# A change to a kernel

A Trainium2 kernel in raw Bass. Each change is traced through the code before it is run; then its result is given, and at the end why.

## The inputs

The reference program's inputs, by name, type and shape:

~~~text
x: float32 [8, 256, 512]
ctx_2048: float32 [8, 256, 512]
L0_xattn_Wh: float32 [4, 128, 128]
L0_xattn_wg_w: float32 [512, 512]
L0_xattn_wo_w: float32 [512, 512]
L0_xattn_gn_gamma: float32 [512]
L0_xattn_gn_beta: float32 [512]
L0_ffn_w1: float32 [1408, 512]
L0_ffn_w2: float32 [512, 1408]
L0_ffn_w3: float32 [1408, 512]
L1_xattn_Wi: float32 [1536, 16]
L1_xattn_bi: float32 [16]
L1_xattn_Wf: float32 [1536, 16]
L1_xattn_bf: float32 [16]
L1_xattn_ln_scale: float32 [512]
L1_ffn_norm_w: float32 [512]
L1_ffn_gate_w: float32 [32, 512]
L1_ffn_w13: float32 [32, 512, 512]
L1_ffn_w2: float32 [32, 256, 512]
L1_ffn_shared_gate_w: float32 [512, 256]
L1_ffn_shared_up_w: float32 [512, 256]
L1_ffn_shared_down_w: float32 [256, 512]
~~~

## The kernel

This version passes the check below. Parts that the changes do not touch are left out, as marked.

~~~python
from contextlib import ExitStack, contextmanager
import numpy as np
import concourse.bass as bass
from concourse import mybir
ALU = mybir.AluOpType
ACT = mybir.ActivationFunctionType
AX = mybir.AxisListType
F32 = mybir.dt.float32
F32R = mybir.dt.float32r
BF16 = mybir.dt.bfloat16
I32 = mybir.dt.int32
U32 = mybir.dt.uint32
ds = bass.ds
P = 128
B, S, D = 8, 256, 512
KD = D // P
CB = S // P
# ... lines 18 to 24 left out
KF = F0 // P
Q_EPS = 1e-5
ROUND = float(1.5 * 2 ** 23)
NH = 16
DH = D // NH
HG = P // DH
NG = NH // HG
M_EPS = 1e-6
MASKED = -1e30
NE, TOPK, FI = 32, 4, 256
# ... lines 35 to 39 left out
class Steps:
    def __init__(self, eng, sem):
        self.eng, self.sem, self.n, self.base = eng, sem, 0, 0
# ... lines 43 to 51 left out
    def loop(self, lo, hi, per):
        before = self.n
        with self.eng.Fori(lo, hi) as i:
            self.base, self.n = (i - lo) * per + before, 0
            yield i
            assert self.n == per, f"{self.sem}: {self.n} steps in a round"
        self.base, self.n = 0, before + (hi - lo) * per
def shape_constants():
# ... lines 60 to 69 left out
    ident = np.eye(P, dtype=np.float32)
    future = np.where(r[:, None] <= r[None, :], 0.0, MASKED).astype(np.float32)
    before = (r[:, None] < r[None, :]).astype(np.float32)
    iota = np.broadcast_to(r.astype(np.float32), (P, P))
    token = (np.arange(NT)[None, :] * P + r[:, None] - T).astype(np.float32)
    return np.concatenate([decay, ident, future, before, iota, token], 1)
# ... lines 76 to 78 left out
def program(nc, a, out, upto=99):
    with ExitStack() as top:
        held = [ExitStack(), []]
        def sem(name):
            held[1].append(held[0].enter_context(nc.semaphore(name)))
            return held[1][-1]
        def clear_semaphores():
            with nc.Block() as block:
                @block.gpsimd
                def _(pool):
                    nums = sorted(s.num for s in held[1])
                    runs = [n for n in nums if n - 1 not in nums]
                    for lo in runs:
                        hi = next(n for n in range(lo, 257) if n not in nums)
                        pool.sem_clear(range(lo, hi))
# ... lines 94 to 102 left out
        ident = sbuf(top, "ident", [P, P])
# ... lines 104 to 108 left out
        early = (sbuf(front, "m_wraw", [P, 3 * KD, 2 * NH]), sbuf(front, "m_bias", [2 * NH, 1]),
                 sbuf(front, "ln_scale", [P, D]), sbuf(front, "future", [P, P]))
        kt_d = scratch_dram("kt_d", [B, P, KD * S])
        vc_d = scratch_dram("vc_d", [B, P, CB * D])
        with ExitStack() as st:
# ... lines 114 to 116 left out
            with ExitStack() as sr:
                retention(nc, sr, sem, sbuf, psum, a, x, x_rows, ctx_rows, ident, powers, tern, w_mean, raw, kt_d, vc_d, upto)
            if upto >= 2:
                bit_ffn(nc, st, sem, sbuf, psum, a, x, ident, powers, tern, w_mean, early)
        clear_semaphores()
        if upto >= 3:
            tail = Tail(front, sbuf)
            with ExitStack() as st:
                mlstm(nc, st, sem, sbuf, psum, scratch_dram, a, x, ident, powers, early, tail, kt_d, vc_d, upto)
        if upto >= 4:
            with ExitStack() as st:
                experts(nc, st, sem, sbuf, psum, scratch_dram, y_d, a, x, ident, powers, early[2], early[3], tail, out)
# ... lines 129 to 136 left out
class Norm:
# ... lines 138 to 145 left out
    def stats(self, steps, sources, eps):
        for c, src in enumerate(sources):
            steps.did(self.nc.vector.bn_stats(self.st6[:, c, :], src))
# ... lines 149 to 155 left out
    def power(self, pool, powers, n, lanes):
        pool.wait_ge(self.var_ready, n)
        self.nc.gpsimd.tensor_tensor(self.rstd[:, 0:lanes], self.ve[:, 0:lanes],
                                     powers[:, 0:1].to_broadcast([P, lanes]), ALU.pow).then_inc(self.rstd_ready, 1)
def retention(nc, st, sem, sbuf, psum, a, x, x_rows, ctx_rows, ident, powers, tern, w_mean, raw, kt_d, vc_d, upto):
# ... lines 161 to 171 left out
    def load_raw(eng, j, dst):
        src = a[f"L0_ffn_{names[j]}"].rearrange("(j p) d -> p j d", p=P)
        eng.dma_start(dst[:].rearrange("p (j d) -> p j d", j=src.shape[1]), src).then_inc(raw_in[j], 16)
    def abs_sum(act, j, src):
        act.wait_ge(raw_in[j], 16)
        nc.scalar.activation(tern[names[j]][:], src[:], ACT.Abs, accum_out=rsum[:, j:j + 1]).then_inc(abs_done, 1)
# ... lines 178 to 183 left out
    def to_grid(steps, weights, start, n):
        cols = ds(start, n)
        for j, src in weights:
            steps.did(nc.vector.tensor_scalar(src[:, cols], src[:, cols], wrec[:, j:j + 1], ROUND, ALU.mult, ALU.add))
    def off_grid(steps, weights, start, n):
        cols = ds(start, n)
        steps.settle()
        for j, src in weights:
            steps.did(nc.vector.tensor_scalar(src[:, cols], src[:, cols], ROUND, 1.0, ALU.subtract, ALU.min))
    def to_bf16(steps, weights, start, n):
        cols = ds(start, n)
        steps.settle()
        for j, src in weights:
            steps.did(nc.vector.tensor_scalar(tern[names[j]][:, cols], src[:, cols], -1.0, None, ALU.max))
# ... lines 198 to 201 left out
    with ExitStack() as sa:
# ... lines 203 to 215 left out
        vmean = sbuf(sa, "v_mean", [P, CB, NH])
# ... lines 217 to 222 left out
        xn_ready, xt_ps, ct_ps, xt_sb, ct_sb = (sem(n) for n in ("xn_ready", "xt_ps", "ct_ps", "xt_sb", "ct_sb"))
# ... lines 224 to 228 left out
        def _(sp):
            sp.dma_start(x[:, 0:CB, :], x_rows[:, 0:CB, :]).then_inc(x_in[0], 16)
            sp.dma_start(ident[:], a["consts"][:, C_ID:C_ID + P]).then_inc(ident_in, 16)
# ... lines 232 to 237 left out
            def keep_keys(b):
                sp.wait_ge(ct_sb, 2 * b + 2)
                sp.dma_start(kt_d[ds(b, 1)].rearrange("b p n -> p (b n)"),
                             ct[:].rearrange("p k n -> p (k n)")).then_inc(kt_out, 16)
            def keep_values(b, u):
                sp.wait_ge(vc_ready, b + 1)
                sp.dma_start(vc_d[ds(b, 1)].rearrange("b p n -> p (b n)"),
                             cx[:, u].rearrange("p c d -> p (c d)")).then_inc(vc_out[u], 16)
            with sp.Fori(0, B // 2 - 1) as i:
                for u in range(2):
                    at_b = 2 * CB * i + CB * (2 + u)
                    sp.wait_ge(x_in[u], 16 * i + 16)
                    sp.dma_start(x[:, ds(at_b, CB), :], x_rows[:, ds(at_b, CB), :]).then_inc(x_in[u], 16)
# ... lines 251 to 253 left out
                    sp.dma_start(cx[:, u], ctx_rows[:, ds(at_b, CB), :]).then_inc(c_in[u], 16)
# ... lines 255 to 276 left out
        def _(dve):
            steps = Steps(dve, dve_step)
            def normalise(b, i, u):
                dve.wait_ge(x_in[u], 16 * i + 16)
                norm.stats(steps, [x[:, CB * b + c, :] if isinstance(b, int) else x[:, ds(CB * b + c, 1), :]
                                   for c in range(CB)], LN_EPS)
                dve.wait_ge(norm.rstd_ready, b + 1)
                for c in range(CB):
                    nc.vector.tensor_scalar(xn[:, c, :], x[:, ds(CB * b + c, 1), :], norm.mv[:, c, 0:1],
# ... lines 286 to 290 left out
            def centre(u):
# ... lines 292 to 294 left out
                nc.vector.tensor_tensor(heads, heads, vmean[:].unsqueeze(3).to_broadcast([P, CB, NH, DH]),
                                        ALU.subtract).then_inc(vc_ready, 1)
            def batch(b, u, nxt):
# ... lines 298 to 301 left out
                for c in range(CB):
                    dve.wait_ge(v_ps, 2 * b + c + 1)
                    nc.vector.tensor_copy(vt[:, ds(CB * b + c, 1), :], ring[1 + c][:]).then_inc(v_sb, 1)
# ... lines 305 to 327 left out
        def _(act):
            def batch(b):
                for c in range(CB):
                    act.wait_ge(xt_ps, 2 * b + c + 1)
                    nc.scalar.copy(xt[:, :, c * P:(c + 1) * P],
                                   ring[2 * c][:].rearrange("p (k n) -> p k n", n=P)).then_inc(xt_sb, 1)
# ... lines 334 to 337 left out
                for c in range(2):
                    act.wait_ge(w_ps, 2 * b + c + 1)
                    nc.scalar.activation(wt[:, 2 * c:2 * c + 2, ds(S * b, S)],
# ... lines 341 to 347 left out
        def _(pe):
# ... lines 349 to 351 left out
            for h in range(H0):
                last = nc.tensor.transpose(ring[0][:, h * P:(h + 1) * P], wh[:, h, :], ident[:])
# ... lines 354 to 362 left out
            def turn(dst, src, done):
                for k in range(KD):
                    last = nc.tensor.transpose(dst[:, k * P:(k + 1) * P], src[:, k * P:(k + 1) * P], ident[:])
                last.then_inc(done, 1)
            def batch(b, i, u, first=False):
# ... lines 368 to 377 left out
                for c in range(CB):
                    pe.wait_ge(xt_sb, 2 * b + c + 1)
# ... lines 380 to 412 left out
    with ExitStack() as sb_:
# ... lines 414 to 428 left out
        QUIET = 3
# ... lines 430 to 440 left out
        def _(pool):
# ... lines 442 to 444 left out
            nc.gpsimd.tensor_tensor(wrec[:, 1:3], w_mean[:, 1:3], powers[:, 1:2].to_broadcast([P, 2]),
# ... lines 446 to 448 left out
        def pv(b):
            for c in range(CB):
                for h in range(H0):
                    col = c * P
                    nc.tensor.matmul(o_bank[c][:, h * P:(h + 1) * P], at[:, h * S + col:h * S + col + P],
                                     vt[:, ds(CB * b, 1), h * P:(h + 1) * P], start=True, stop=False)
                    second = ones[:] if c == 0 else at[:, H0 * S + h * P:H0 * S + (h + 1) * P]
                    last = nc.tensor.matmul(o_bank[c][:, h * P:(h + 1) * P], second,
                                            vt[:, ds(CB * b + 1, 1), h * P:(h + 1) * P], start=False, stop=True)
                last.then_inc(o_ps, 1)
        @block.tensor
        def _(pe):
            def batch(b, first=False, final=False, with_means=False):
                for c in range(CB):
# ... lines 463 to 465 left out
                    for k in range(KD):
                        last = nc.tensor.transpose(y_bank[c][:, k * P:(k + 1) * P], y[:, c, k * P:(k + 1) * P], ident[:])
# ... lines 468 to 491 left out
        def _(act):
            def batch(b):
                for c in range(CB):
                    act.wait_ge(y_ps, 2 * b + c + 1)
                    for k in range(KD):
                        last = nc.scalar.activation(zt[:, c, k * P:(k + 1) * P], y_bank[c][:, k * P:(k + 1) * P],
                                                    ACT.Identity, bias=bet[:, k:k + 1], scale=gam[:, k:k + 1])
# ... lines 499 to 501 left out
            def rest(lo, hi):
                with act.Fori(lo, hi) as b:
# ... lines 504 to 510 left out
        def _(dve):
# ... lines 512 to 521 left out
            def gate(b):
                for c in range(CB):
                    dve.wait_ge(y_scaled, 2 * b + c + 1)
                    z = zt[:, c, :].rearrange("p (k n) -> p k n", n=P)
                    nc.vector.tensor_tensor(z, z, wt[:, :, ds(S * b + c * P, P)], ALU.mult).then_inc(z_ready, 1)
            def residual(b, c):
                dve.wait_ge(p_ps, 2 * b + c + 1)
                nc.vector.tensor_tensor(x[:, ds(CB * b + c, 1), :], x[:, ds(CB * b + c, 1), :], p_bank[c][:],
                                        ALU.add).then_inc(x_added, 1)
            weights = [(1, raw), (2, raw2)]
            part = KF * D // (B - 1 - QUIET)
# ... lines 533 to 536 left out
            def batch(b, piece=None, last_piece=None):
                gate(b)
                if last_piece is not None:
                    normalise(b + 1, between=lambda: to_bf16(steps, weights, last_piece * part, part))
# ... lines 541 to 545 left out
                if piece is not None:
                    if last_piece is None:
                        dve.wait_ge(mean_ready, 2)
                    to_grid(steps, weights, piece * part, part)
                residual(b, 1)
                if piece is not None:
                    off_grid(steps, weights, piece * part, part)
# ... lines 553 to 559 left out
            to_bf16(steps, weights, (B - 2 - QUIET) * part, part)
            for c in range(CB):
                residual(B - 1, c)
def bit_ffn(nc, st, sem, sbuf, psum, a, x, ident, powers, tern, w_mean, early):
# ... lines 564 to 606 left out
    for src, dst in (("w1", w1t), ("w3", w3t)):
        for k in range(KD):
            for j0 in range(0, KF, KA):
                n = min(KA, KF - j0)
                jobs.append(([tern[src][:, (j0 + j) * D + k * P:(j0 + j) * D + (k + 1) * P] for j in range(n)],
# ... lines 612 to 629 left out
    def _(sp):
        wraw, bias, lns, future = early
        for k, n in enumerate(("Wi", "Wf")):
            sp.dma_start(wraw[:, :, k * NH:(k + 1) * NH],
                         a["L1_xattn_" + n].rearrange("(k p) n -> p k n", p=P)).then_inc(early_in, 16)
        for k, n in enumerate(("bi", "bf")):
            sp.dma_start(bias[k * NH:(k + 1) * NH, :],
                         a["L1_xattn_" + n].rearrange("(p o) -> p o", o=1)).then_inc(early_in, 16)
        sp.dma_start(lns[:], a["L1_xattn_ln_scale"].rearrange("(o d) -> o d", o=1).partition_broadcast(P)
                     .rearrange("p o d -> p (o d)")).then_inc(early_in, 16)
        sp.dma_start(future[:], a["consts"][:, C_FUT:C_FUT + P]).then_inc(early_in, 16)
        sp.wait_ge(early_in, 96)
    @block.gpsimd
    def _(pool):
# ... lines 644 to 646 left out
        def scales(t, par):
            pool.wait_ge(xs_ready, t + 1)
            after(pool, u_used, t - 1)
            nc.gpsimd.tensor_tensor(d13[:, par], deq[:, par:par + 1].to_broadcast([P, 2]), w_mean[:, 0:2],
# ... lines 651 to 669 left out
    def _(pe):
        pe.wait_ge(idb_ready, 1)
        for n, (pieces, _) in enumerate(jobs):
            if n >= NB:
                pe.wait_ge(wt_sb[n % 2], (n - NB) // 2 + 1)
            for j, piece in enumerate(pieces):
# ... lines 676 to 684 left out
        def up(par, bank, wgt, done, chunks):
            for n in chunks:
                lo, hi = 512 * n, min(512 * n + 512, F0)
                for k in range(KD):
                    last = nc.tensor.matmul(bank[:, n, 0:hi - lo], xqt[:, par, k, :], wgt[:, k, lo:hi],
# ... lines 690 to 728 left out
    def _(act):
        def normal(t):
            act.wait_ge(nmr_ready, t + 1)
            after(act, xq_ready, t)
            nc.scalar.activation(xn[:], x[:, ds(t, 1), :].rearrange("p o d -> p (o d)"), ACT.Identity,
                                 bias=nmr[:], scale=norm.rstd[:, 0:1]).then_inc(xn_ready, 1)
        def grid_x(t):
            act.wait_ge(xs_ready, t + 1)
            act.wait_ge(xn_ready, t + 1)
            nc.scalar.activation(xn[:], xn[:], ACT.Identity, bias=round_up[:], scale=scl[:]).then_inc(xa_ready, 1)
        def grid_h(t):
            act.wait_ge(hs_ready, t + 1)
            nc.scalar.activation(hid[:], hid[:], ACT.Identity, bias=round_up[:], scale=hscl[:]).then_inc(ha_ready, 1)
# ... lines 742 to 744 left out
        def silu(t, par):
# ... lines 746 to 748 left out
            nc.scalar.activation(sil[:], g_bank[:].rearrange("p n f -> p (n f)")[:, 0:F0], ACT.Silu,
                                 scale=d13[:, par, 0:1]).then_inc(sil_ready, 1)
# ... lines 751 to 768 left out
        def weight_copies(lo, hi):
            for n in range(lo, hi):
# ... lines 771 to 788 left out
    def _(dve):
        steps = Steps(dve, dve_step)
        nc.vector.tensor_copy(identb[:], ident[:]).then_inc(idb_ready, 1)
        def spread(src, bigs, step, scale, ready):
            steps.then(nc.vector.tensor_reduce(bigs[:], src[:], AX.X, ALU.max, apply_absolute_value=True))
            steps.then(nc.vector.tensor_scalar(step, bigs[:], Q_EPS, 1.0 / 127.0, ALU.max, ALU.mult))
            nc.vector.reciprocal(scale[:], step).then_inc(ready, 1)
        def integers(dst, src, done):
            nc.vector.tensor_scalar(dst[:], src[:], ROUND, 127.0, ALU.subtract, ALU.min).then_inc(done, 1)
        def moments(t):
            after(dve, xn_ready, t)
            norm.stats(steps, [x[:, ds(t, 1), :]], LN_EPS)
        def spread_x(t, par):
# ... lines 802 to 804 left out
            spread(xn, big, deq[:, par:par + 1], scl, xs_ready)
# ... lines 806 to 809 left out
        def hidden(t, par):
# ... lines 811 to 816 left out
            spread(hid, hbig, hdeq[:, par:par + 1], hscl, hs_ready)
# ... lines 818 to 822 left out
        def residual(t, par):
            dve.wait_ge(o_ps, t + 1)
            row = x[:, ds(t, 1), :]
# ... lines 826 to 840 left out
        def weight_copies(lo, hi):
            for n in range(lo, hi):
# ... lines 843 to 856 left out
        tiles(lambda lo, hi: steps.loop(lo, hi, 14), tile, tile, tile)
# ... lines 858 to 861 left out
class Tail:
    W = DH + 1
    def __init__(self, st, sbuf):
        n = CB * NH
# ... lines 866 to 870 left out
        heads = lambda v: v.rearrange("p (c h e) -> p c h e", c=CB, h=NH)
# ... lines 872 to 874 left out
def mlstm(nc, st, sem, sbuf, psum, scratch_dram, a, x, ident, powers, early, tail, kt_d, vc_d, upto):
    BH = B * NH
# ... lines 877 to 879 left out
    negm_d = scratch_dram("negm_d", [BH, S])
    qt_d = scratch_dram("qt_d", [B, P, KD * S])
    wraw, bias, lns, future = early
    g_t = sbuf(st, "g_t", [P, CB, BH])
# ... lines 884 to 886 left out
    gts = sbuf(st, "m_gts", [2 * NH, B, S])
    norms = [Norm(nc, st, sem, sbuf, f"ln2{u}", CB) for u in range(2)]
    names = ("ig", "fg", "soft", "cum", "g", "m", "negm", "fl", "zero")
    ig, fg, soft, cum, g, mx, negm, fl, zero = (sbuf(st, "d_" + n, [BH, S]) for n in names)
    qt = sbuf(st, "h_qt", [P, 2, KD, S])
    kt = sbuf(st, "h_kt", [P, 2, KD, S])
    cx = sbuf(st, "h_cx", [P, 2, CB, D])
    nm = sbuf(st, "h_negm", [P, 2, NH, 3, P])
    gst = sbuf(st, "h_g", [P, 2, CB, NH])
    va = sbuf(st, "h_v", [P, 2, CB, NH + WIDE - 1, W])
    dm = sbuf(st, "h_d", [P, 2, HG, 3, P])
    cm = sbuf(st, "h_c", [P, 2, HG, 3 * P])
    hr = [sbuf(st, "h_raw", [P, CB, NH, W])[:], tail.raw]
    hb = tail.h
# ... lines 901 to 906 stand in the diff
    later, floor_t = kept[:, 0:P], kept[:, P:P + CB * BH].rearrange("p (c n) -> p c n", c=CB)
    w_sum, a_step, g_step, xn_ready, xt_ps, xt_sb, g_ps, g_sb = (
        sem("m_" + n) for n in ("w_sum", "a_step", "g_step", "xn_ready", "xt_ps", "xt_sb", "g_ps", "g_sb"))
    kt_in = [sem(f"m_kt_in{u}") for u in range(2)]
    q_stored = [sem(f"m_q_stored{u}") for u in range(2)]
    rows_in = [sem(f"d_rows_in{n}") for n in range(2)]
    soft_step, soft_ready, fl_in, g_ready, fl_ready, t_ps, t_sb, negm_ready, negm_out = (
        sem("d_" + n) for n in ("soft_step", "soft_ready", "fl_in", "g_ready", "fl_ready", "t_ps", "t_sb",
                                "negm_ready", "negm_out"))
# ... lines 916 to 921 stand in the diff
                                "c_ready", "pv_ps", "h_sb", "h_read", "scaled", "sq_ready",
                                "var_ready", "rs_ready", "factor_ready", "pool_step"))
    block = st.enter_context(nc.Block())
    OPEN = 2
    HF = NH // 2
    HH = HG // 2
    def after(eng, semaphore, value):
        if not isinstance(value, int) or value > 0:
            eng.wait_ge(semaphore, value)
# ... lines 931 to 936 left out
    def part(n):
        return slice(BB * NH * n, BB * NH * (n + 1))
    @block.sync
    def _(sp):
# ... lines 941 to 943 left out
        def store_q(b):
            sp.wait_ge(xt_sb, 2 * b + 2)
            sp.dma_start(qt_d[b:b + 1].rearrange("b p n -> p (b n)"),
                         aq[:, b % 2].rearrange("p k n -> p (k n)")).then_inc(q_stored[b % 2], 16)
        def gate_rows(b):
            sp.wait_ge(g_sb, b + 1)
            for k, dst in enumerate((ig, fg)):
                sp.dma_start(dst[NH * b:NH * (b + 1), :], gts[NH * k:NH * (k + 1), b, :]).then_inc(rows_in[b // BB], 16)
        def store_negm(n):
            sp.wait_ge(negm_ready, n + 1)
            sp.dma_start(negm_d[part(n), :], negm[part(n), :]).then_inc(negm_out, 16)
# ... lines 955 to 965 stand in the diff
            sp.dma_start(kt[:, u].rearrange("p k n -> p (k n)"),
                         kt_d[ds(b, 1)].rearrange("b p n -> p (b n)")).then_inc(qk_ld[u], 16)
        keys(0)
        keys(1)
        for b in range(B - 1):
            store_q(b)
            if b + 2 < B:
                sp.wait_ge(g_ps, b + 1)
# ... lines 974 to 987 stand in the diff
        for u in range(2):
            sp.wait_ge(q_stored[u], 16 * (B // 2))
        store_negm(1)
        sp.wait_ge(negm_out, 32)
        with sp.Fori(0, B // 2 - 1) as i:
            for u in range(2):
                done = 2 * i + u
                sp.wait_ge(v_staged, done + 1)
                values(done + 2, u)
                sp.wait_ge(d_ready, NG * done + NG)
                decays(done + 2, u)
# ... lines 999 to 1001 left out
    def _(pool):
# ... lines 1003 to 1006 left out
        def finish(b, u):
            pool.wait_ge(h_sb, NG * b + NG)
            nc.gpsimd.tensor_tensor(hb, hr[u][:, :, :, 0:DH],
                                    lns[:].rearrange("p (h e) -> p h e", e=DH).unsqueeze(1).to_broadcast([P, CB, NH, DH]),
                                    ALU.mult).then_inc(scaled, 1)
            pool.wait_ge(var_ready, OPEN + b + 1)
            nc.gpsimd.tensor_tensor(rs.rearrange("p c h -> p (c h)"), var.rearrange("p c h -> p (c h)"),
                                    powers[:, 0:1].to_broadcast([P, CB * NH]), ALU.pow).then_inc(rs_ready, 1)
# ... lines 1015 to 1018 left out
            steps.then(nc.gpsimd.tensor_tensor(hb, hb, rs.unsqueeze(3).to_broadcast([P, CB, NH, DH]), ALU.mult))
            rows = x[:, ds(CB * b, CB), :]
# ... lines 1021 to 1028 left out
    def _(act):
        steps = Steps(act, soft_step)
        def queries(b):
# ... lines 1032 to 1034 left out
            for c in range(CB):
                act.wait_ge(xt_ps, 2 * b + c + 1)
                nc.scalar.copy(aq[:, u, :, c * P:(c + 1) * P],
                               qk[:, 2 * u + c, :].rearrange("p (k n) -> p k n", n=P)).then_inc(xt_sb, 1)
        def gates(b):
            act.wait_ge(g_ps, b + 1)
            nc.scalar.activation(gts[:, b, :], gbank[b % 2], ACT.Identity, bias=bias[:]).then_inc(g_sb, 1)
        def soft_log(n):
            r = part(n)
            act.wait_ge(rows_in[n], 2 * BB * 16)
# ... lines 1045 to 1053 stand in the diff
        def stage_v(b, m, u):
            act.wait_ge(v_ld[u], 16 * m + 16)
            nc.scalar.copy(va[:, u, :, 0:NH, 0:DH], cx[:, u].rearrange("p c (h e) -> p c h e", e=DH)).then_inc(v_staged, 1)
        def decays(b, k, u):
            n = NG * b + k
            if k == 0:
                act.wait_ge(g_staged, b + 1)
            act.wait_ge(masked, n + 1)
            after(act, c_ready, 2 * (n - 1))
            for j in range(HG):
                h = HG * k + j
                nc.scalar.activation(dm[:, k % 2, j, 0:2, :], nm[:, u, h, 0:2, :], ACT.Exp, bias=gst[:, u, 0, h:h + 1])
                last = nc.scalar.activation(dm[:, k % 2, j, 2, :], nm[:, u, h, 2, :], ACT.Exp, bias=gst[:, u, 1, h:h + 1])
            last.then_inc(d_ready, 1)
        def take(b, k, u):
# ... lines 1069 to 1072 left out
            nc.scalar.copy(hr[u][:, :, HG * k:HG * (k + 1), :], pvb[k % 2][:, :, 0:HG, :]).then_inc(h_sb, 1)
# ... lines 1074 to 1076 left out
            act.wait_ge(factor_ready, OPEN + b)
            nc.scalar.activation(nrm, hr[u][:, :, :, DH], ACT.Abs).then_inc(h_read, 1)
            nc.scalar.activation(sq, hr[u][:, :, :, 0:DH], ACT.Square).then_inc(sq_ready, 1)
        def batch(b, m, u, first=False, final=False):
            for k in range(NG):
                if k < NG - 1:
                    decays(b, k + 1, u)
                elif not final:
                    stage_g(b + 1, m + u, 1 - u)
                    decays(b + 1, 0, 1 - u)
# ... lines 1087 to 1093 stand in the diff
                    take(b - 1, NG - 1, 1 - u)
                if k == 0 and not first:
                    square(b - 1, 1 - u)
# ... lines 1097 to 1116 stand in the diff
    def _(pe):
        def turn(b):
            u = b % 2
            for c in range(CB):
                pe.wait_ge(xn_ready, 2 * b + c + 1)
                if b >= 2:
                    pe.wait_ge(xt_sb, 2 * (b - 2) + c + 1)
                for k in range(KD):
                    last = nc.tensor.transpose(qk[:, 2 * u + c, k * P:(k + 1) * P], xn[:, c, k * P:(k + 1) * P], ident[:])
                last.then_inc(xt_ps, 1)
        def gates(b):
            u = b % 2
            pe.wait_ge(kt_in[u], 16 * (b // 2) + 16)
            pe.wait_ge(xt_sb, 2 * b + 2)
            if b >= 2:
                pe.wait_ge(g_sb, b - 1)
            for k in range(2 * KD):
                kk = (k + KD) % (2 * KD)
# ... lines 1135 to 1147 stand in the diff
                if j % HH == 0:
                    after(pe, c_ready, 2 * n - 1 + j // HH)
                r = slice(DH * j, DH * (j + 1))
                nc.tensor.matmul(qk[:, j, 0:S], kt[r, u, k, 0:P], qt[r, u, k, :], start=True, stop=True)
                last = nc.tensor.matmul(qk[:, j, S:S + P], kt[r, u, k, P:S], qt[r, u, k, P:S], start=True, stop=True)
                if j % HH == HH - 1:
                    last.then_inc(qk_ps, 1)
        def values(b, k, u):
            n = NG * b + k
            pe.wait_ge(c_ready, 2 * n + 2)
            pe.wait_ge(v_staged, b + 1)
            after(pe, h_sb, n - 1)
            for j in range(HG):
                h = HG * k + j
                c = cm[:, k % 2, j, :]
                pv, near, far = pvb[k % 2], va[:, u, 0, h:h + WIDE, :], va[:, u, 1, h:h + WIDE, :]
                span = slice(j, j + WIDE)
                nc.tensor.matmul(pv[:, 0, span, :], c[:, 0:P], near, start=True, stop=True)
                nc.tensor.matmul(pv[:, 1, span, :], c[:, P:2 * P], near, start=True, stop=False)
                last = nc.tensor.matmul(pv[:, 1, span, :], c[:, 2 * P:3 * P], far, start=False, stop=True)
            last.then_inc(pv_ps, 1)
        def batch(b, m, u, first=False):
            pe.wait_ge(qk_ld[u], 32 * m + 32)
            for k in range(NG):
                scores(b, k, u)
                if k:
                    values(b, k - 1, u)
# ... lines 1175 to 1188 stand in the diff
    @block.vector
    def _(dve):
        gate_steps = Steps(dve, g_step)
        def moments(b):
            norms[b % 2].stats(a_steps, [x[:, CB * b + c, :] for c in range(CB)], LN_EPS)
        def normalise(b):
            norm = norms[b % 2]
            dve.wait_ge(norm.rstd_ready, b // 2 + 1)
            for c in range(CB):
# ... lines 1198 to 1200 left out
                                        norm.rstd[:, c:c + 1], ALU.subtract, ALU.mult).then_inc(xn_ready, 1)
        def gate_scan(n):
            r = part(n)
            dve.wait_ge(soft_ready, n + 1)
            gate_steps.then(nc.vector.scalar_tensor_tensor(soft[r], fg[r], 0.0, soft[r], ALU.min, ALU.subtract))
            gate_steps.then(nc.vector.tensor_tensor_scan(cum[r], soft[r], zero[r], 0.0, ALU.add, ALU.add))
            nc.vector.tensor_tensor(g[r], ig[r], cum[r], ALU.subtract).then_inc(g_ready, 1)
            dve.wait_ge(g_ready, n + 1)
            gate_steps.then(nc.vector.tensor_tensor_scan(mx[r], g[r], g[r], -3e38, ALU.max, ALU.max))
# ... lines 1210 to 1224 stand in the diff
            dve.wait_ge(d_ready, n + 1)
            after(dve, pv_ps, n - 1)
            for f in range(2):
                heads = slice(HH * f, HH * (f + 1))
                dve.wait_ge(qk_ps, 2 * n + f + 1)
                nc.vector.scalar_tensor_tensor(cm[:, k % 2, heads], qk[:, heads, 0:3 * P], float(DH) ** -0.5,
                                               dm[:, k % 2, heads].rearrange("p j c n -> p j (c n)"),
                                               ALU.mult, ALU.mult).then_inc(c_ready, 1)
        def norms_of(b):
            dve.wait_ge(h_read, OPEN + b + 1)
            steps.then(nc.vector.scalar_tensor_tensor(nrm, nrm, M_EPS, floor_t[:, :, ds(b * NH, NH)], ALU.add, ALU.max))
# ... lines 1236 to 1240 left out
        def scale(b):
            steps.then(nc.vector.tensor_tensor(nrm2, nrm, nrm, ALU.mult))
            steps.then(nc.vector.scalar_tensor_tensor(var, var, 1.0 / DH, nrm2, ALU.mult, ALU.mult))
            nc.vector.tensor_scalar(var, var, M_EPS, None, ALU.add).then_inc(var_ready, 1)
        def batch(b, m, u, first=False, final=False):
            for k in range(NG):
                weigh(b, k)
                if k < NG - 2:
                    mask(m, k + 2, u)
                elif not final:
                    mask(m + u, k + 2 - NG, 1 - u)
                if k == 1 and not first:
                    norms_of(b - 1)
                if k == 2 and not first:
                    variance(b - 1)
                if k == 3 and not first:
                    scale(b - 1)
                if first and k == 2:
# ... lines 1259 to 1265 stand in the diff
        gate_steps.did(nc.vector.memset(zero[:], 0.0))
        gate_steps.did(nc.vector.tensor_copy(later, future[:]))
        moments(0)
        moments(1)
        normalise(0)
        for b in range(1, B):
            if b + 1 < B:
                moments(b + 1)
            normalise(b)
        gate_scan(0)
# ... lines 1276 to 1282 stand in the diff
        nc.vector.tensor_copy(tail.floor, floor_t[:, :, (B - 1) * NH:B * NH])
def experts(nc, st, sem, sbuf, psum, scratch_dram, y_d, a, x, ident, powers, lns, count_row, tail, out):
    r_d = scratch_dram("r_d", [T, D + NE + 1])
    logits = sbuf(st, "logits", [P, NT, NE])
    route = sbuf(st, "route", [P, 2, ROUTES], I32)
    unit_tile = sbuf(st, "unit_tile", [P, ROUTES], I32)
    unit_col = sbuf(st, "unit_col", [P, ROUTES], I32)
    lost_t = sbuf(st, "lost_t", [P, NT // 4, P])
    last_round = sbuf(st, "last_round", [P, 1], I32)
    w13 = sbuf(st, "w13", [P, 2, KD, 2 * FI])
# ... lines 1293 to 1300 left out
    def load_w13(eng, e, u):
        eng.dma_start(w13[:, u], a["L1_ffn_w13"][ds(e, 1)].rearrange("e (k p) f -> p (e k) f", p=P)).then_inc(w13_in[u], 16)
# ... lines 1303 to 1306 left out
    def load_w2(eng, e, u):
        eng.dma_start(w2[:, u], a["L1_ffn_w2"][ds(e, 1)].rearrange("e (k p) f -> p (e k) f", p=P)).then_inc(w2_in[u], 16)
    with ExitStack() as sr:
# ... lines 1310 to 1337 left out
        mask = sbuf(sr, "rt_mask", [P, NT, NE])
# ... lines 1339 to 1345 left out
        lo = sbuf(sr, "rt_lo", [P, NT * TOPK])
        hi = sbuf(sr, "rt_hi", [P, NT * TOPK])
# ... lines 1348 to 1407 left out
        def _(sp):
            sp.dma_start(nw[:], a["L1_ffn_norm_w"].rearrange("(o d) -> o d", o=1).partition_broadcast(P)
# ... lines 1410 to 1443 left out
        def _(pool):
# ... lines 1445 to 1447 left out
            def mean_square(b):
                pool.wait_ge(me_ready, b + 1)
                nc.gpsimd.tensor_tensor(rr[:], me[:], powers[:, 0:1].to_broadcast([P, CB]), ALU.pow).then_inc(rr_ready, 1)
            def tail_scale():
                nc.gpsimd.tensor_tensor(tail.h, tail.raw[:, :, :, 0:DH],
                                        lns[:].rearrange("p (h e) -> p h e", e=DH).unsqueeze(1).to_broadcast([P, CB, NH, DH]),
                                        ALU.mult).then_inc(t_scaled, 1)
            def tail_power(c):
                pool.wait_ge(t_var, 1)
                nc.gpsimd.tensor_tensor(tail.rs[:, c], tail.var[:, c], powers[:, 0:1].to_broadcast([P, NH]),
# ... lines 1458 to 1479 left out
        def _(act):
# ... lines 1481 to 1497 left out
            def hot(t):
# ... lines 1499 to 1502 left out
                nc.scalar.activation(ohs[:, q, :, 0, :], ohhi[:, t % HI_DEEP], ACT.Copy, scale=unit[:, 0:1])
                nc.scalar.activation(ohs[:, q, :, 1, :], ohhi[:, t % HI_DEEP], ACT.Copy,
                                     scale=float(t - NT)).then_inc(hot_ready, 1)
# ... lines 1506 to 1519 left out
            nc.scalar.activation(ex[:], ex[:], ACT.Exp).then_inc(ex_ready, 1)
# ... lines 1521 to 1536 left out
        def _(pe):
            pe.wait_ge(e_in, 32)
            for k in range(KD):
                last = nc.tensor.transpose(lbank[:, k * NE:(k + 1) * NE], gw[:, k * P:(k + 1) * P], ident[0:NE, 0:NE])
# ... lines 1541 to 1544 left out
            def turn(b):
# ... lines 1546 to 1548 left out
                for c in range(CB):
                    for k in range(KD):
                        last = nc.tensor.transpose(tbank[c][:, k * P:(k + 1) * P], r[:, b % 2, c, k * P:(k + 1) * P], ident[:])
# ... lines 1552 to 1628 left out
            for n in range(4):
                last = nc.tensor.matmul(tile_bank[:, n], utile_w[:, n], ident[:], start=True, stop=True)
# ... lines 1631 to 1633 left out
            for h in range(NT // 4):
                last = nc.tensor.transpose(lost_bank[:, h, :], lost[:, 4 * h:4 * h + 4, :].rearrange("p t e -> p (t e)"), ident[:])
# ... lines 1636 to 1650 left out
            nc.tensor.transpose(turn_bank, token_of[:], ident[:]).then_inc(turn_ps, 1)
# ... lines 1652 to 1656 left out
        def _(dve):
            steps = Steps(dve, dve_step)
            def tail_variance():
                own = tail.raw[:, :, :, DH]
                steps.then(nc.vector.scalar_tensor_tensor(tail.nrm, own, -1.0, own, ALU.mult, ALU.max))
                steps.then(nc.vector.scalar_tensor_tensor(tail.nrm, tail.nrm, M_EPS, tail.floor, ALU.add, ALU.max))
# ... lines 1663 to 1667 left out
                nc.vector.tensor_scalar(tail.var, tail.var, M_EPS, None, ALU.add).then_inc(t_var, 1)
            def tail_add():
# ... lines 1670 to 1672 left out
                steps.then(nc.vector.tensor_tensor(tail.h, tail.h, tail.rs.unsqueeze(3).to_broadcast([P, CB, NH, DH]), ALU.mult))
# ... lines 1674 to 1686 left out
            def mean_square(b):
                dve.wait_ge(ms_ready, CB * b + CB)
                nc.vector.tensor_scalar(me[:], ms[:], 1.0 / D, M_EPS, ALU.mult, ALU.add).then_inc(me_ready, 1)
# ... lines 1690 to 1758 left out
            nc.vector.tensor_tensor(ex[:], logits[:], m8[:, :, 0:1].to_broadcast([P, NT, NE]),
# ... lines 1760 to 1762 left out
            for k in range(TOPK):
                steps.did(nc.vector.tensor_tensor(oh[:, k], iota[:, 0:NE].unsqueeze(1).to_broadcast([P, NT, NE]),
                                                  ef[:, :, k:k + 1].to_broadcast([P, NT, NE]), ALU.is_equal))
            middle(2)
            steps.settle()
            steps.then(nc.vector.tensor_tensor(mask[:], oh[:, 0], oh[:, 1], ALU.add))
            steps.then(nc.vector.tensor_tensor(mask[:], mask[:], oh[:, 2], ALU.add))
            steps.then(nc.vector.tensor_tensor(mask[:], mask[:], oh[:, 3], ALU.add))
            nc.vector.tensor_copy(maskb[:].rearrange("p (t n) -> p t n", n=NE), mask[:]).then_inc(mask_ready, 1)
# ... lines 1772 to 1774 left out
            steps.then(nc.vector.tensor_tensor(ex[:], ex[:], mask[:], ALU.mult))
# ... lines 1776 to 1778 left out
            steps.then(nc.vector.tensor_tensor(weights[:, :, 0:NE], ex[:], es[:].unsqueeze(2).to_broadcast([P, NT, NE]), ALU.mult))
# ... lines 1780 to 1809 left out
            steps.did(nc.vector.tensor_copy(utile_w[:, 3], wcol[:].to_broadcast([P, P])))
# ... lines 1811 to 1813 left out
            steps.did(nc.vector.tensor_copy(utile_w[:, 0], first[:].to_broadcast([P, P])))
            steps.did(nc.vector.tensor_copy(utile_w[:, 2], spare[:].to_broadcast([P, P])))
            steps.did(nc.vector.tensor_scalar(unit2[:], unit[:], float(ROUTES), None, ALU.add))
            steps.then(nc.vector.tensor_copy(utile_w[:, 1], utile[:].to_broadcast([P, P])))
# ... lines 1818 to 1820 left out
            steps.then(nc.vector.scalar_tensor_tensor(pos[:], starts[:].unsqueeze(1).to_broadcast([P, NT, NE]), float(P),
# ... lines 1822 to 1824 left out
            nc.vector.scalar_tensor_tensor(lost[:], lost[:], float(2 ** -20), mask[:], ALU.mult, ALU.mult).then_inc(lost_ready, 1)
# ... lines 1826 to 1838 left out
            steps.did(nc.vector.tensor_copy(lo[:], flat(li)))
            steps.then(nc.vector.tensor_copy(hi[:], flat(bi)))
            dve.wait_ge(unit_in, 2)
            def hot(t):
# ... lines 1843 to 1845 left out
                for k in range(TOPK):
                    c = slice(TOPK * t + k, TOPK * t + k + 1)
                    nc.vector.tensor_scalar(ohhi[:, t % HI_DEEP, k, :], iotab[:], hi[:, c], None, ALU.is_equal)
                if t >= DEEP:
                    dve.wait_ge(hot_used, t - DEEP + 1)
                for k in range(TOPK):
                    c = slice(TOPK * t + k, TOPK * t + k + 1)
                    last = nc.vector.tensor_scalar(ohlo[:, q, k, :], iotab[:], lo[:, c], None, ALU.is_equal)
# ... lines 1854 to 1881 left out
            nc.vector.tensor_copy(final_row[:], turn_bank[:, P - 1:P].to_broadcast([P, P])).then_inc(turned_ready, 1)
# ... lines 1883 to 1890 left out
    with ExitStack() as se:
        SPLIT = 4
        w13p = [sbuf(se, f"x_w13_{p}", [P, SPLIT, KD, 2 * FI], F32R) for p in ("hi", "lo")]
        w2p = [sbuf(se, f"x_w2_{p}", [P, SPLIT, KI, D], F32R) for p in ("hi", "lo")]
        ox = [sbuf(se, f"x_ox{q}", [P, 2], I32) for q in range(2)]
        rw = sbuf(se, "x_rw", [P, 2])
        xt = [[sbuf(se, f"x_t{s}_{p}", [P, KD, P], F32R) for p in ("hi", "lo")] for s in range(2)]
        gs = [sbuf(se, f"x_gs{s}", [P, FI]) for s in range(2)]
        av = [sbuf(se, f"x_av{s}", [P, FI]) for s in range(2)]
        avt = [[sbuf(se, f"x_avt{s}_{p}", [P, KI, P], F32R) for p in ("hi", "lo")] for s in range(2)]
# ... lines 1901 to 1937 left out
        def code_of(eng, j):
            return eng.value_load(unit_tile[0:1, ds(j, 1)], min_val=0, max_val=NE * STRIDE - 1)
        def token_rows(dram, t, n):
            return dram.rearrange("(t p) d -> p t d", p=P)[:, t:t + n, :]
        def column_of(eng, j):
            return eng.value_load(unit_col[0:1, ds(j, 1)], min_val=0, max_val=NE)
# ... lines 1944 to 1979 left out
        def _(sp):
# ... lines 1981 to 1997 left out
            for g, size in enumerate(PIECES):
# ... lines 1999 to 2008 left out
        def _(pe):
            def turn(n, q, s):
                pe.wait_ge(got[q][s], 16 * n + 16)
                for k in range(KD):
                    last = nc.tensor.transpose(xbank[s][:, k * P:(k + 1) * P], xg[q][s][:, k * P:(k + 1) * P], ident[:])
                last.then_inc(xt_ps, 1)
            def up(i, s, e):
                at = ds(e % SPLIT, 1)
                hi, lo = xt[s]
                pe.wait_ge(w13_lo, e + 1)
                pe.wait_ge(xt_lo, 2 * i + s + 1)
                for k in range(KD):
                    nc.tensor.matmul(hbank[s], hi[:, k, :], w13p[0][:, at, k, :], start=k == 0, stop=False)
                    nc.tensor.matmul(hbank[s], hi[:, k, :], w13p[1][:, at, k, :], start=False, stop=False)
                    last = nc.tensor.matmul(hbank[s], lo[:, k, :], w13p[0][:, at, k, :], start=False, stop=k == KD - 1)
                last.then_inc(h_ps, 1)
            def turn_act(i, s):
                pe.wait_ge(av_ready, OPEN + 2 * i + s + 1)
                for f in range(KI):
                    last = nc.tensor.transpose(abank[s][:, f * P:(f + 1) * P], av[s][:, f * P:(f + 1) * P], ident[:])
                last.then_inc(at_ps, 1)
            def down(i, s, e, between=None):
                at = ds(e % SPLIT, 1)
                hi, lo = avt[s]
# ... lines 2033 to 2035 left out
                for f in range(KI):
                    nc.tensor.matmul(obank[s], hi[:, f, :], w2p[0][:, at, f, :], start=f == 0, stop=False)
                    nc.tensor.matmul(obank[s], hi[:, f, :], w2p[1][:, at, f, :], start=False, stop=False)
# ... lines 2039 to 2041 left out
                for f in range(KI):
                    last = nc.tensor.matmul(obank[s], lo[:, f, :], w2p[0][:, at, f, :], start=False, stop=f == KI - 1)
# ... lines 2044 to 2112 left out
        def _(act):
            def turned(i, q, s, first=False):
# ... lines 2115 to 2118 left out
                nc.scalar.copy(rw[:, s:s + 1], xg[q][s][:, ds(D + column_of(act, j), 1)]).then_inc(rw_ready, 1)
# ... lines 2120 to 2166 left out
        def _(dve):
            def lo_part(dst, src, hi):
                return nc.vector.tensor_tensor(dst, src, hi.bitcast(F32), ALU.subtract)
# ... lines 2170 to 2178 left out
            def split(e):
                at, raw = ds(e % SPLIT, 1), ds(e % 2, 1)
# ... lines 2181 to 2198 left out
            def gather_rows(r, q):
                nc.vector.tensor_copy(ix[q][:], route[:, 1, ds(2 * r, 2)]).then_inc(ix_ready, 1)
            def scatter_rows(r, q, before):
# ... lines 2202 to 2204 left out
                nc.vector.tensor_copy(ox[q][:], route[:, 0, ds(2 * r, 2)]).then_inc(ox_ready, 1)
            def round_of(r, q, more=True, before=None, opening=False, ahead=True):
# ... lines 2207 to 2220 left out
                if opening:
# ... lines 2222 to 2226 left out
            def last_slots():
                steps.then(nc.vector.tensor_copy(slot_i[:, 0], route[:, 0, ds(4 * n + 2, 2)]))
# ... lines 2229 to 2236 left out
            def one_hot(dst, s, t0, t1):
                return nc.vector.tensor_tensor(dst, slot_lo[:, s].unsqueeze(1).to_broadcast([P, t1 - t0, P]),
                                               slot_hi[:, s, t0:t1].unsqueeze(2).to_broadcast([P, t1 - t0, P]), ALU.mult)
            def one_hots_early():
                steps.then(nc.vector.tensor_copy(four, ident[0:NE, 0:NE].unsqueeze(1).to_broadcast([NE, 4, NE])))
                for s in range(2):
                    nc.vector.tensor_tensor(hot_last[s][:], slot_lo[:, s, 0:NE].unsqueeze(1).to_broadcast([P, 4, NE]),
                                            slot_hi[:, s, NT + 1:NT + 2].unsqueeze(2).to_broadcast([P, 4, NE]), ALU.mult)
# ... lines 2245 to 2255 left out
            round_of(0, 0, opening=True)
# ... lines 2257 to 2295 left out
~~~

## The check

Each version is built for the chip and then run in the instruction-level simulator with its race detector on. The run must end, and the outputs must be finite and agree with the reference within bounds. A version can fail by a data race, a semaphore race, a deadlock, NaN or inf, wrong values, a read of memory that it has not written, or a refusal by the build. The simulator fills memory that was never written with NaN and refuses most reads of bytes that still belong to an earlier tile.

## Change 1, to the kernel above

~~~diff
--- before.py
+++ after.py
@@ -901,6 +901,7 @@
     sq, nrm, nrm2, var, rs = tail.sq, tail.nrm, tail.nrm2, tail.var, tail.rs
     qk = psum(st, "h_qk", [P, HG, 512])
     pvb = [psum(st, f"h_pv{i}", [P, CB, HG + WIDE - 1, W]) for i in range(2)]
+    opening = qk[:, 0:HG // 2, :].rearrange("p j (h s) -> p (j h) s", s=S)
     gbank = [t[:].rearrange("p c h w -> p (c h w)")[0:2 * NH, 0:S] for t in pvb]
     tg = psum(st, "d_tg", [P, 2, CB, BH])
     kept = psum(st, "h_kept", [P, P + CB * BH])
@@ -916,6 +917,7 @@
     rows_ld = [[sem(f"h_rows_ld{u}{f}") for f in range(2)] for u in range(2)]
     qk_ld = [sem(f"h_qk_ld{u}") for u in range(2)]
     v_ld = [sem(f"h_v_ld{u}") for u in range(2)]
+    spread = sem("h_spread")
     (fills, dve_step, g_staged, v_staged, masked, d_ready, qk_ps, c_ready, pv_ps, h_sb, h_read, scaled,
      sq_ready, var_ready, rs_ready, factor_ready, pool_step) = (
         sem("h_" + n) for n in ("fills", "dve_step", "g_staged", "v_staged", "masked", "d_ready", "qk_ps",
@@ -955,11 +957,13 @@
         def values(b, u):
             sp.dma_start(cx[:, u].rearrange("p c d -> p (c d)"),
                          vc_d[ds(b, 1)].rearrange("b p n -> p (b n)")).then_inc(v_ld[u], 16)
+        def decay_rows(b, u, lo, hi):
+            sp.dma_start(nm[:, u, lo:hi, 0:2, :].rearrange("p h c s -> p h (c s)"),
+                         negm_d[ds(b * NH + lo, hi - lo), :].rearrange("(o h) s -> o h s", o=1)
+                         .partition_broadcast(P).rearrange("p o h s -> p (o h) s")).then_inc(rows_ld[u][lo // HF], 16)
         def decays(b, u):
             for f in range(2):
-                sp.dma_start(nm[:, u, HF * f:HF * (f + 1), 0:2, :].rearrange("p h c s -> p h (c s)"),
-                             negm_d[ds(b * NH + HF * f, HF), :].rearrange("(o h) s -> o h s", o=1)
-                             .partition_broadcast(P).rearrange("p o h s -> p (o h) s")).then_inc(rows_ld[u][f], 16)
+                decay_rows(b, u, HF * f, HF * (f + 1))
         def scores(b, u):
             sp.dma_start(qt[:, u].rearrange("p k n -> p (k n)"),
                          qt_d[ds(b, 1)].rearrange("b p n -> p (b n)")).then_inc(qk_ld[u], 16)
@@ -974,14 +978,15 @@
                 keys(b + 2)
             gate_rows(b)
             if b == 5:
-                values(0, 0)
+                store_negm(0)
                 sp.wait_ge(q_stored[0], 16)
                 scores(0, 0)
+                values(0, 0)
         store_q(B - 1)
-        store_negm(0)
+        sp.wait_ge(negm_out, 16)
+        decay_rows(0, 0, HG, HF)
+        decay_rows(0, 0, HF, NH)
         gate_rows(B - 1)
-        sp.wait_ge(negm_out, 16)
-        decays(0, 0)
         values(1, 1)
         scores(1, 1)
         decays(1, 1)
@@ -1045,9 +1050,9 @@
             steps.then(nc.scalar.activation(soft[r], fg[r], ACT.Abs))
             steps.then(nc.scalar.activation(soft[r], soft[r], ACT.Exp, scale=-1.0))
             nc.scalar.activation(soft[r], soft[r], ACT.Ln, bias=1.0).then_inc(soft_ready, 1)
-        def floors(n):
-            act.wait_ge(fl_in, n + 1)
-            nc.scalar.activation(fl[part(n)], fl[part(n)], ACT.Exp, scale=-1.0).then_inc(fl_ready, 1)
+        def floors():
+            act.wait_ge(fl_in, 2)
+            nc.scalar.activation(fl[:], fl[:], ACT.Exp, scale=-1.0).then_inc(fl_ready, 1)
         def stage_g(b, m, u):
             after(act, c_ready, 2 * NG * (b - 1))
             nc.scalar.copy(gst[:, u], g_t[:, :, ds(b * NH, NH)]).then_inc(g_staged, 1)
@@ -1087,7 +1092,7 @@
                 if first and k == 1:
                     soft_log(1)
                 if first and k == 3:
-                    floors(1)
+                    floors()
                 if k:
                     take(b, k - 1, u)
                 elif not first:
@@ -1097,20 +1102,19 @@
             if not final:
                 stage_v(b + 1, m + u, 1 - u)
             if first:
-                act.wait_ge(t_sb, 4)
+                act.wait_ge(t_sb, 3)
         queries(0)
         for b in range(1, B):
             queries(b)
             if b == B - 3:
                 soft_log(0)
             gates(b - 1)
+        act.wait_ge(t_sb, 1)
+        stage_g(0, 0, 0)
+        decays(0, 0, 0)
         gates(B - 1)
         act.wait_ge(fills, 1)
-        floors(0)
         stage_v(0, 0, 0)
-        act.wait_ge(t_sb, 2)
-        stage_g(0, 0, 0)
-        decays(0, 0, 0)
         batches(act.Fori, lambda *v: batch(*v, first=True), batch, lambda *v: batch(*v, final=True))
         take(B - 1, NG - 1, 1)
     @block.tensor
@@ -1135,13 +1139,24 @@
                 last = nc.tensor.matmul(gbank[u], wraw[:, kk, :], aq[:, u, kk, :] if kk < KD else ak[:, u, kk - KD, :],
                                         start=k == 0, stop=k == 2 * KD - 1)
             last.then_inc(g_ps, 1)
-        def turn_back(n):
+        def turn_gates(n):
             r = part(n)
-            for j, (src, ready) in enumerate(((g, g_ready), (fl, fl_ready))):
-                pe.wait_ge(ready, n + 1)
-                for c in range(CB):
-                    last = nc.tensor.transpose(tg[:, j, c, r], src[r, c * P:(c + 1) * P], ident[r, r])
-                last.then_inc(t_ps, 1)
+            pe.wait_ge(g_ready, n + 1)
+            for c in range(CB):
+                last = nc.tensor.transpose(tg[:, 0, c, r], g[r, c * P:(c + 1) * P], ident[r, r])
+            last.then_inc(t_ps, 1)
+        def turn_floors():
+            pe.wait_ge(fl_ready, 1)
+            for c in range(CB):
+                last = nc.tensor.transpose(tg[:, 1, c, :], fl[:, c * P:(c + 1) * P], ident[:])
+            last.then_inc(t_ps, 1)
+        def spread_rows():
+            pe.wait_ge(negm_ready, 1)
+            pe.wait_ge(xt_sb, 2 * B - 2)
+            r = part(0)
+            for j in range(HG):
+                last = nc.tensor.matmul(opening[:, j], ident[r, j:j + 1].to_broadcast([BH // 2, P]), negm[r, :], start=True, stop=True)
+            last.then_inc(spread, 1)
         def scores(b, k, u):
             n = NG * b + k
             for j in range(HG):
@@ -1175,14 +1190,18 @@
                 elif not first:
                     values(b - 1, NG - 1, 1 - u)
             if first:
-                turn_back(1)
+                turn_gates(1)
+                turn_floors()
         pe.wait_ge(w_sum, 1)
         turn(0)
         for b in range(1, B):
             turn(b)
             gates(b - 1)
+        turn_gates(0)
+        spread_rows()
         gates(B - 1)
-        turn_back(0)
+        pe.wait_ge(xt_sb, 2 * B)
+        pe.wait_ge(masked, 1)
         pe.wait_ge(g_sb, B)
         batches(pe.Fori, lambda *v: batch(*v, first=True), batch, batch)
         values(B - 1, NG - 1, 1)
@@ -1210,15 +1229,23 @@
             nc.vector.tensor_scalar(negm[r], mx[r], -1.0, None, ALU.mult).then_inc(negm_ready, 1)
             nc.vector.tensor_tensor(fl[r], cum[r], mx[r], ALU.add).then_inc(fl_in, 1)
         def gate_columns(n):
-            dve.wait_ge(t_ps, 2 * n + 2)
+            dve.wait_ge(t_ps, n + 1)
             nc.vector.tensor_copy(g_t[:, :, part(n)], tg[:, 0, :, part(n)]).then_inc(t_sb, 1)
-            nc.vector.tensor_scalar(floor_t[:, :, part(n)], tg[:, 1, :, part(n)], M_EPS, None, ALU.add).then_inc(t_sb, 1)
+        def floor_columns():
+            dve.wait_ge(t_ps, 3)
+            nc.vector.tensor_scalar(floor_t, tg[:, 1], M_EPS, None, ALU.add).then_inc(t_sb, 1)
         steps = Steps(dve, dve_step)
         def mask(m, k, u):
             heads = slice(HG * k, HG * (k + 1))
             dve.wait_ge(rows_ld[u][k // 2], 16 * m + 16)
             nc.vector.tensor_tensor(nm[:, u, heads, 0::2, :], nm[:, u, heads, 0:2, :],
                                     later.unsqueeze(1).unsqueeze(1).to_broadcast([P, HG, 2, P]),
+                                    ALU.add).then_inc(masked, 1)
+        def first_mask():
+            dve.wait_ge(spread, 1)
+            nc.vector.tensor_copy(nm[:, 0, 0:HG, 1, :], opening[:, :, P:S])
+            nc.vector.tensor_tensor(nm[:, 0, 0:HG, 0::2, :], opening.rearrange("p h (c s) -> p h c s", s=P),
+                                    future[:].unsqueeze(1).unsqueeze(1).to_broadcast([P, HG, 2, P]),
                                     ALU.add).then_inc(masked, 1)
         def weigh(b, k):
             n = NG * b + k
@@ -1259,7 +1286,8 @@
                     gate_scan(1)
             if first:
                 gate_columns(1)
-                dve.wait_ge(t_sb, 4)
+                floor_columns()
+                dve.wait_ge(t_sb, 3)
         a_steps = Steps(dve, a_step)
         nc.vector.tensor_tensor(wraw[:, KD:2 * KD, :], wraw[:, KD:2 * KD, :], wraw[:, 2 * KD:3 * KD, :],
                                 ALU.add).then_inc(w_sum, 1)
@@ -1276,7 +1304,7 @@
         gate_columns(0)
         dve.sem_inc(h_read, OPEN)
         dve.sem_inc(var_ready, OPEN)
-        mask(0, 0, 0)
+        first_mask()
         mask(0, 1, 0)
         batches(lambda lo, hi: steps.loop(lo, hi, 10), lambda *v: batch(*v, first=True), batch,
                 lambda *v: batch(*v, final=True))
~~~

### Trace

1. The hunks in order.
- H1: `opening`, a view of `qk[:, 0:2, :]` as [P, 4, 256]: heads 0,1 in the first `qk` bank, heads 2,3 in the second.
- H2: new semaphore `spread`.
- H3: `decay_rows(b, u, lo, hi)` loads `nm[:, u, lo:hi, 0:2]` and adds 16 to `rows_ld[u][lo // HF]`.
- H4 (SP): `store_negm(0)` moves into `b == 5`; `decays(0, 0)` becomes loads of heads 4:8 and 8:16, ahead of `gate_rows(7)`.
- H5 (ACT): `floors()` covers all of `fl`, waits `fl_in >= 2`.
- H6, H7 (ACT): `t_sb` waits 4→3 and 2→1; `stage_g(0)` and `decays(0,0,0)` move ahead of `gates(7)`; `floors(0)` is removed.
- H8 (PE): `turn_back` splits into `turn_gates(n)` and `turn_floors()`; new `spread_rows()` writes `opening`.
- H9 (PE): new order, new waits `xt_sb >= 16`, `masked >= 1`.
- H10 (DVE): `gate_columns` waits `t_ps >= n+1`; new `floor_columns`, `first_mask`.
- H11, H12 (DVE): `floor_columns()` called, `t_sb >= 3`; `mask(0,0,0)` becomes `first_mask()`.

2. Numbers: DH=32, HG=4, NG=4, HF=8, HH=2, BH=128. `part(0)`, `part(1)` cover 128 rows, so BB=4 and `part(0)` is partitions 0:64. One tag `qk[:, j, :]` is 512 fp32, one bank.

3. Counts. `t_ps`: `turn_gates(0)` gives 1, `turn_gates(1)` 2, `turn_floors` 3; DVE waits 1, 2, 3. `t_sb`: `gate_columns(0)` 1, `gate_columns(1)` 2, `floor_columns` 3; ACT waits 1 before `stage_g(0)` and 3 at the end of batch 0. `fl_ready` gets one increment, waited as 1. `fl_in` reaches 2 after `gate_scan(1)`. `masked` still gets one increment for group 0. `rows_ld[0][0]` gets 16 from the 4:8 load (`4 // 8 = 0`), `rows_ld[0][1]` 16 from 8:16, so `mask(0,1,0)` waits 16 on the right load. All totals agree.

4. Can the opening deadlock? SP at b=5 waits `negm_ready >= 1`, which needs `gate_scan(0)`, after `normalise(7)` on DVE. Lines 1198 to 1200 are left out; `xn` is indexed by `c` alone, so `normalise(7)` depends at most on PE `turn(6)`. PE order: `turn(5), gates(4), turn(6), gates(5), turn(7), gates(6)`. `gates(4..6)` need keys 4, 5, 6, issued at b=2, 3, 4; `keys(7)` is issued at b=5 before `gate_rows(5)` and `store_negm(0)`. `soft_log(0)` needs `rows_in[0] >= 128`, from `gate_rows(0..3)`, all issued. ACT `queries(7)` has left-out waits (1032 to 1034); a wait there on `store_q(5)` is met, since it is issued at the top of b=5. So `negm_ready` arrives, and SP goes on to b=6.

5. ACT then waits `t_sb >= 1` (PE `turn_gates(0)` after `gates(6)`, needs `g_ready >= 1`), then `masked >= 1` (`first_mask` needs `spread`, which needs `negm_ready` and `xt_sb >= 14`, from `queries(6)`). None needs ACT `gates(7)`. PE `gates(7)` needs `g_sb >= 6`. SP `gate_rows(7)` waits `g_sb >= 8`, after `decays(0,0,0)`, which needs nothing later on SP. No cycle forms.

6. Batch 0. ACT `soft_log(1)` at k=1, DVE `gate_scan(1)` at k=2, ACT `floors()` at k=3 after `decays(1,0,1)`, which needs `masked >= 5` from DVE k=2 (`mask(m+u, 0, 1)`). PE runs `turn_gates(1)`, `turn_floors()` after its k loop; these need `g_ready >= 2` and `fl_ready`, both produced without a later PE step. SP `decays(1, 1)` needs only `negm_out >= 16`. The chain closes.

7. Does `spread_rows` overwrite live data in `qk`? `turn(b)` writes banks `2*u + c`: even b use banks 0,1, odd b banks 2,3. The last user of banks 0,1 is `turn(6)`, read by `queries(6)`, whose copies bring `xt_sb` to 14. `pe.wait_ge(xt_sb, 2 * B - 2)` is 14. `queries(7)` meanwhile reads banks 2,3, which `opening` does not touch. Closed.

8. Operands of the new matmul. Stationary `ident[0:64, j:j+1]` broadcast to [64, 128], moving `negm[0:64, :]` [64, 256], both from partition 0; output [128, 256] fp32, half a bank. Row j of `negm` is batch 0, head j, copied to every partition, the same values the removed DMA part brought. Two `start=True` matmuls share a bank; the Trainium skill (PSUM) states that such a flag clears bits and leaves the data, and nothing accumulates here. On a zero-step column pattern for the stationary operand, the Trainium skill (TensorE: Matmul & The Clock Gate) admits column steps from -1,023 to 1,024 for the fast load and excludes fp32 from it; it states no refusal. Whether the builder accepts it stays open.

9. `first_mask` values. The old `mask` reads slots 0,1 and writes slots 0,2, leaving slot 1 raw. The new copy writes slot 1 from `opening[:, :, 128:256]`, the add writes slots 0,2 from both halves plus `future`. `later` is a copy of `future`, loaded in `bit_ffn` under `early_in >= 96`. One PSUM input, one SBUF input: legal. Heads 0:4 are disjoint from the DMA into heads 4:16.

10. Is the copy, which carries no increment, ordered before ACT's read of `nm[:, 0, h, 0:2, :]`? ACT waits `masked >= 1`, raised by the add that follows the copy on the same DVE queue. The Trainium skill (PSUM) states the VectorE queue is strict FIFO and engine-attached increments fire on completion; its warning concerns trailing sequencer instructions, and the add is an engine instruction. The two writes are disjoint and neither reads the other's output. The same wait covers PE: `masked >= 1` precedes `scores(0,0)` overwriting banks 0,1, and `xt_sb >= 16` covers banks 2,3.

11. The `tg` bank: [2, 2, 128] fp32 is 2 KiB, one bank. `turn_gates(1)` writes it after DVE `gate_columns(0)` read it; PE has waited `masked >= 1`, raised later on DVE. In batch 0, `gate_columns(1)` waits only `t_ps >= 2`, raised by `turn_gates(1)`. PE goes straight on to `turn_floors()`, whose only wait is `fl_ready >= 1`, and writes `tg[:, 1, c, :]` on all 128 partitions.

12. Does anything order DVE's read `tg[:, 0, :, part(1)]` against those writes? The old code waited `t_ps >= 2n+2`, after both transposes. Now `turn_floors` waits on no `t_sb`, and the DVE copy waits on no third `t_ps`. `fl_ready` comes from ACT, none of whose waits before `floors()` (`fl_in`, `masked >= 5` and `c_ready` among them) depends on `gate_columns(1)`. `fl_ready` is likely set by then, so the two run together. Bytes differ, but bank and quadrants are the same: a TensorE write beside a VectorE read, a PSUM bank collision whether or not columns are disjoint.

13. Remaining. `turn_floors` transposes `fl` [128, 128] with full `ident`; both halves were written by `gate_scan(0)` and `(1)` before `fl_in = 2`. `floor_t` is first read by `norms_of(0)` in batch 1, after `t_sb >= 3`. `floor_columns` writes the `kept` bank, used by DVE alone in the printed lines. `scores(0,0)` loads after `q_stored[0] >= 16`, the wait unchanged and now later.

14. Weighing. Counts, values and liveness hold. The unordered pair in step 12 exists on every schedule. The builder question of step 8 would come earlier but no printed rule supports a refusal. The forecast is a PSUM bank conflict on `tg` between `turn_floors` and `gate_columns(1)`.

Verdict before the run: it fails with a data race (chance of passing: 22 in 100).

### Result

The version failed with a data race.

~~~text
PsumBankConflict: PSUM bank conflict (core 0): PE WRITE(d_tg) and the earlier DVE READ(d_tg) both use PSUM bank 6, partitions 0-31, and nothing orders them: the earlier instruction is DVE instruction #600 and engine PE is only synchronized with DVE instructions through #596.
Prior Instruction I-4397 : DVE TensorCopy wait:S[d_t_ps]>=2 out=[dt.float32@g_t_set+64:[[256, 128], [128, 2], [1, 64]]] in=[dt.float32@d_tg_set+64:[[512, 128], [128, 2], [1, 64]]]  update:S[d_t_sb]++1
Current Instruction I-3807 :  PE Matmult wait:S[d_fl_ready]>=1 out=[dt.float32@d_tg_set+256:[[512, 128], [1, 128]]] in=[dt.float32@ident_set:[[128, 128], [1, 128]], dt.float32@d_fl_set:[[256, 128], [1, 128]]] start_tensor_calc=True stop_tensor_calc=True is_transpose=True tile_size=(128, 128) tile_position=(0, 0) 
~~~

## Trying a fix

Step 12 found this fault: PE I-3807 is `turn_floors`, waiting only `fl_ready>=1`; DVE I-4397 (#600) is `gate_columns(1)`, and PE knows DVE only through #596. The repair can order that read before the write; its second `t_sb` increment does so.

~~~diff
--- before.py
+++ after.py
@@ -1147,4 +1147,5 @@
             last.then_inc(t_ps, 1)
         def turn_floors():
+            pe.wait_ge(t_sb, 2)
             pe.wait_ge(fl_ready, 1)
             for c in range(CB):
~~~

`gate_columns(1)` needs only `t_ps >= 2`, from `turn_gates(1)`, which PE issues before the new wait, so no cycle forms. The third `t_sb` increment follows the first two on DVE, so the count is not raced. `floor_columns` already waits for `t_ps >= 3`, and nothing writes `tg` afterwards. The remaining risk is a fault in the later batches, which the first run did not show; the printed waits there look unchanged. Chance of passing: 88 in 100.

The patched version passed the check.

The run confirms that the added wait clears the conflict in the simulator; the patched version was not run on a chip. It cures the fault, since the floor transposes now follow the copy. It gives up the freedom of those transposes, and of the PE work queued behind them, to run beside or before that copy, and keeps every part of the change. Holding the second `gate_columns` copy back until the third `t_ps` increment would be another place to mend.

## Why change 1 failed

The rule comes from the Trainium skill (PSUM): two engines may not touch one bank and quadrant together, even at disjoint columns. In the original kernel `t_ps >= 2 * n + 2` held the copy until all four transposes of `turn_back(n)` had finished.

A chip would be harmed whenever the two overlap in time: that page reports status 1004 and wrong data for the colliding reader (not run).

The trace in hindsight. The trace's forecast was right. Steps 11 and 12 decided it.

Step 6 is false in "SP `decays(1, 1)` needs only `negm_out >= 16`": it is issued behind `gate_rows(7)`, which waits `g_sb >= 8`. Step 5 had shown that wait is met, so the finding of no cycle stands.

Step 4 rested on left-out lines for the waits in `normalise` and `queries`, and step 2 inferred BB=4; the message's 64-wide read at offset 64 confirms that value.

The doubt of step 8 is settled for the builder, which accepted the broadcast stationary operand. The patched version keeps `spread_rows` and `first_mask`, so steps 7, 9 and 10 hold in the simulator.

To carry over. When PE writes into one PSUM bank are split into separately signalled steps and a reader's wait is lowered to an earlier signal, check each later PE write to that bank in the quadrants that the reader touches for an ordering against the read, even where the columns are disjoint.
